# A change to a kernel

A Trainium2 kernel in raw Bass. Each change is traced through the code before it is run; then its result is given, and at the end why.

## The inputs

From the reference program:

~~~python
kernel_name = 'mk_prb_d1_jaxref_r8_9cd6d6'
~~~

The reference program's inputs, by name, type and shape:

~~~text
L0_attn_x: float32 [32, 256, 128]
L0_attn_W_x: float32 [256, 128]
L0_attn_b_x: float32 [256]
L0_attn_W_g: float32 [256, 128]
L0_attn_b_g: float32 [256]
L0_attn_conv_w: float32 [256, 1, 3]
L0_attn_conv_b: float32 [256]
L0_attn_A_raw: float32 [256, 16]
L0_attn_B_ssm: float32 [256, 16]
L0_attn_C_ssm: float32 [256, 16]
L0_attn_W_dt: float32 [256, 128]
L0_attn_b_dt: float32 [256]
L0_attn_W_out: float32 [128, 256]
L0_attn_b_out: float32 [128]
L0_attn_ln_g: float32 [128]
L0_attn_ln_b: float32 [128]
L0_ffn_W1: float32 [8, 128, 512]
L0_ffn_b1: float32 [8, 512]
L0_ffn_W2: float32 [8, 512, 128]
L0_ffn_b2: float32 [8, 128]
~~~

## The kernel

This version passes the check below. Parts that the changes do not touch are left out, as marked.

~~~python
from contextlib import ExitStack
import concourse.bass as bass
from concourse import mybir
ALU = mybir.AluOpType
ACT = mybir.ActivationFunctionType
AX_X = mybir.AxisListType.X
F32 = mybir.dt.float32
F32R = mybir.dt.float32r
BF16 = mybir.dt.bfloat16
I32 = mybir.dt.int32
U32 = mybir.dt.uint32
P = 128
Q = 32
NQ = P // Q
FT = 256
EPS = 1e-5
SOFT = 20.0
DT_MIN, DT_MAX = 0.001, 2.0
def ssm_moe_layer(nc, x, W_x, b_x, W_g, b_g, conv_w, conv_b, A_raw, B_ssm, C_ssm, W_dt, b_dt,
                  W_out, b_out, ln_g, ln_b, W1, b1, W2, b2, out):
    B, L, D = x.shape
    H, S = A_raw.shape
    E, _, DFF = W1.shape
    assert D == P and H % P == 0 and DFF % P == 0 and L % P == 0
    NTOK = B * L
    NT = NTOK // P
    HB = H // P
    KB = DFF // P
    NC = L // Q
    BC = B * NC
    CH = 512
    NCH = NTOK // CH
    TPC = CH // P
    NG = P // NQ
    NPAIR = HB * NG // 2
    PPB = NG // 2
    MAXT = (NTOK + E * (FT - 1)) // FT
    ROWS = (MAXT + 2) * FT
    PIECES = [0, NT // 8, NT // 2, NT]
    QT = len(PIECES) - 1
    NACT = [6, 16, 21]
    XT8 = NT // 8
    GB = 4
    NGATE = B // GB
    FH = FT // P
    NPM = 6
    AVF = 3
    NYP = 8
    with ExitStack() as ctx:
        def sb(name, shape, dt=F32):
            return ctx.enter_context(nc.sbuf_tensor(name, shape, dt))
        def sem(name):
            return ctx.enter_context(nc.semaphore(name))
        xs_dram = nc.dram_tensor("sorted_tokens", [ROWS, D], F32).ap()
        ys_dram = nc.dram_tensor("sorted_outputs", [ROWS, D], F32).ap()
        RA = sb("RA", [P, NTOK])
        RB = sb("RB", [P, HB, NTOK])
        RC = sb("RC", [P, HB, NTOK])
        XN = RA[:, :].rearrange("p (t d) -> p t d", d=D)
        UT = [RA[:, :].rearrange("p (g c) -> p g c", g=NG), RC[:, 0, :].rearrange("p (g c) -> p g c", g=NG)]
        YT = [RC[:, 1, :], RA[:, :]]
        INTRA = RB[:, 0, :].rearrange("p (g m) -> p g m", m=P)
        NGRP = HB * NG
        INJ = RB[:, 1, 0:NGRP * NQ * S].rearrange("p (g m) -> p g m", m=NQ * S)
        READ = RB[:, 1, NGRP * NQ * S:NGRP * NQ * S + NPAIR * P].rearrange("p (r m) -> p r m", m=P)
        RR = sb("RR", [P, 7 * CH], F32R)
        xh = [RR[:, s * CH:(s + 1) * CH] for s in range(2)]
        xl = [RR[:, (2 + s) * CH:(3 + s) * CH] for s in range(2)]
        PW = RR[:, 4 * CH:4 * CH + 2 * 3 * HB * P].rearrange("p (v j m) -> p v j m", v=2, m=P)
        W1h = [RR[:, o * DFF:(o + 1) * DFF] for o in (0, 1, 4)]
        W1l = [RR[:, o * DFF:(o + 1) * DFF] for o in (2, 3, 5)]
        XT = RR[:, 6 * DFF:6 * DFF + 2 * FT]
        XTF = sb("XTF", [P, FT])
        AR = sb("AR", [P, 11 * CH])
        xin = [AR[:, s * CH:(s + 1) * CH].rearrange("p (t d) -> p t d", d=D) for s in range(2)]
        mb = [AR[:, (2 + s) * CH:(3 + s) * CH] for s in range(2)]
        eb = [AR[:, (4 + s) * CH:(5 + s) * CH] for s in range(2)]
        junk = AR[:, 6 * CH:7 * CH]
        W2S = [AR[:, s * DFF:(s + 1) * DFF].rearrange("p (k d) -> p k d", k=KB) for s in range(3)]
        RAWX = sb("RAWX", [P, DFF])
        W1RAW = [AR[:, 3 * CH:4 * CH], AR[:, 9 * CH:10 * CH], AR[:, 10 * CH:11 * CH], RAWX[:, :]]
        def raw_slot(k):
            return k + 1 if k < 2 else 0 if k % 2 == 0 else 3
        def raw_loads(k):
            return sum(raw_slot(j) == raw_slot(k) for j in range(k + 1))
        HID = [AR[:, (4 + 2 * n) * CH:(6 + 2 * n) * CH].rearrange("p (k t) -> p k t", k=KB) for n in range(2)]
        XSIN = AR[:, 8 * CH:8 * CH + FT].rearrange("p (h d) -> p h d", h=FH)
        YSB = AR[:, 8 * CH + FT:9 * CH].rearrange("p (h d) -> p h d", h=FH)
        TG = AR[:, 9 * CH:11 * CH]
        identity = sb("identity", [P, P])
        vrows = sb("vrows", [8 + E * KB, P])
        VC = sb("VC", [P, 8 + E * KB])
# ... lines 93 to 120 left out
        posi = sb("posi", [P, NT], U32)
# ... lines 122 to 131 left out
        FST = [sb(f"FST{k}", [P, 8, 6]) for k in range(2)]
        fs = [[sb(f"fs{n}_{k}", [P, 8]) for n in range(5)] for k in range(3)]
        o = [0]
        def carve(region, n, dt=F32):
            a = region[:, o[0]:o[0] + n]
            o[0] += n
            return a if dt == F32 else a.bitcast(dt)
        RC1 = RC[:, 1, :]
        ZERO = carve(RC1, 10 * D)
        ST = carve(RC1, NT * 6).rearrange("p (t k) -> p t k", k=6)
        lt = [carve(RC1, NT) for _ in range(12)]
        xd = carve(RC1, 2 * NT).rearrange("p (t k) -> p t k", k=2)
        ti = carve(RC1, NT, I32)
        OH = carve(RC1, E * NT // 2, BF16)
        PI = carve(RC1, E * NT)
        PA = carve(RC1, E * NT)
        ONE = carve(RC1, E * NT)
        ULT = carve(RC1, P // 2, BF16)
        ONEB = carve(RC1, P // 2, BF16)
        e9 = carve(RC1, E + 1)
        ts9 = carve(RC1, E + 1)
        e8 = [carve(RC1, E) for _ in range(5)]
        e8i = carve(RC1, E, I32)
        WRAW = carve(RC1, (3 * HB + HB) * D).rearrange("p (j d) -> p j d", d=D)
        NS2 = HB * S * (Q + 1)
        o[0] = 0
        EX = carve(RC1, NS2).rearrange("p (b s j) -> p b s j", b=HB, s=S)
        ER = carve(RC1, HB * S * Q).rearrange("p (b s j) -> p b s j", b=HB, s=S)
        KP = carve(RC1, HB * (2 * Q - 1)).rearrange("p (b j) -> p b j", b=HB)
        TA = carve(RC1, HB * (Q + 1) * Q)
        TB = carve(RC1, HB * (Q + 1) * Q)
        D0 = [AR[:, 0:2 * BC], RAWX[:, :]]
        SX = [AR[:, 2 * (n + 1) * BC:2 * (n + 2) * BC] for n in range(2)]
        NDUO = NPAIR // 2
        DPB = PPB // 2
        TB8 = 8
        NB8 = NT // TB8
        TC = TB8 * D
        def batch(region, k):
            return region[:, k * TC:(k + 1) * TC].rearrange("p (t d) -> p t d", d=D)
        NAR = NB8 // 2
        GA = [batch(AR[:, 3 * CH:], n) for n in range(NAR)] + [batch(RB[:, 0, 0:NTOK // 2], n) for n in range(NB8 - NAR)]
        TH = NTOK // 4
        VV = [batch(RB[:, 1, o4:], k) for o4 in (0, 2 * TH, TH, 3 * TH) for k in range(2)]
        assert NB8 == 8 and NG * P == NTOK // 2 and NG * NQ * S == NTOK // 4 and PPB * P == NTOK // 4
        PS = ctx.enter_context(nc.psum_tensor("PS", [P, 8, 512], F32))
        ps = [PS[:, n, :] for n in range(8)]
        lng_b = lng[:, :].rearrange("p (o d) -> p o d", o=1).broadcast_to([P, TB8, D])
        def vpsum(n, t):
            return ps[(2 * n + t // 4) % 8][:, (t % 4) * D:(t % 4 + 1) * D]
# ... lines 182 to 205 left out
        s_zero = sem("zero_tile_ready")
        s_fill = sem("sorted_tokens_cleared")
        s_oh = sem("one_hot_ready")
        s_rank = sem("ranks_ready")
        s_bnd = sem("group_bounds_ready")
        s_pos = sem("positions_ready")
        s_scat = sem("tokens_scattered")
        s_xin = [sem(f"chunk_copied_{s}") for s in range(2)]
        s_xt = [sem(f"chunk_transposed_{s}") for s in range(2)]
        s_hi = [sem(f"chunk_high_ready_{s}") for s in range(2)]
        s_lo = [sem(f"chunk_low_ready_{s}") for s in range(2)]
        s_pr = [[sem(f"projected_{n}_{hb}") for hb in range(HB)] for n in ("dt", "u", "g")]
        s_min = [sem(f"clamped_ready_{hb}") for hb in range(HB)]
# ... lines 219 to 234 left out
        s_xs = sem("sorted_tile_loaded")
        s_tt = sem("sorted_tile_transposed")
        s_xtr = sem("sorted_tile_in_place")
        s_xlo = sem("sorted_tile_low_ready")
        s_m1 = [sem(f"expert_{n}_hidden") for n in "ab"]
# ... lines 240 to 267 left out
        ZR = 10
        XSR = ROWS // P
        NZ = -(-XSR // ZR)
        YR = (ROWS - NTOK) // P
# ... lines 272 to 282 left out
        NSMALL = len(small)
        def gate_cols(n):
            return slice(n * GB * L, (n + 1) * GB * L)
        def expert_bounds(eng):
            eng.wait_ge(s_bnd, 1)
            return [0] + [eng.value_load(tsi[0:1, e:e + 1], min_val=e, max_val=MAXT) for e in range(1, E + 1)]
        block = ctx.enter_context(nc.Block())
        @block.sync
        def _(sp):
            sp.sem_inc(s_yst, 16)
            for q in range(8):
                sp.dma_start(XN[:, q * XT8:(q + 1) * XT8, :], x_v[:, q * XT8:(q + 1) * XT8, :]).then_inc(s_x[q], 16)
            for dst, src in small:
                sp.dma_start(dst, src, allow_slow_non_contiguous=True).then_inc(s_small, 16)
            sp.wait_ge(s_zero, 1)
            for n in range(NZ):
                w = min(ZR, XSR - n * ZR) * D
                sp.dma_start(xs_z[:, n * ZR * D:n * ZR * D + w], ZERO[:, 0:w]).then_inc(s_fill, 16)
            sp.dma_start(ys_dram[NTOK:ROWS, :].rearrange("(p r) d -> p (r d)", p=P)[:, 0:ZR * D], ZERO).then_inc(s_fill, 16)
# ... lines 302 to 307 left out
            for s in range(2):
                sp.dma_start(xin[s], XN[:, s * TPC:(s + 1) * TPC, :]).then_inc(s_xin[s], 16)
            sp.wait_ge(s_nrm, QT)
            sp.wait_ge(s_nra, QT)
            with sp.Fori(1, NCH // 2) as i:
                for s in range(2):
                    sp.wait_ge(s_xt[s], i)
                    sp.dma_start(xin[s], XN[:, bass.ds((i * 2 + s) * TPC, TPC), :]).then_inc(s_xin[s], 16)
            def load_w1(k):
                sp.dma_start(W1RAW[raw_slot(k)], W1[k % E]).then_inc(s_w1[raw_slot(k)], 16)
            def load_w2(k):
                sp.dma_start(W2S[k % 3], W2[k % E].rearrange("(k p) d -> p k d", p=P)).then_inc(s_w2[k % 3], 16)
                sp.dma_start(b2s[:, k % 3, :], b2[k % E:k % E + 1, :].broadcast_to([P, D])).then_inc(s_w2[k % 3], 16)
            bounds = expert_bounds(sp)
            sp.wait_ge(s_scat, 16 * NT)
            sp.dma_start(XSIN, xs_v[0]).then_inc(s_xs, 16)
            for s in range(2):
                sp.wait_ge(s_xt[s], NCH // 2)
                load_w2(s)
            sp.wait_ge(s_tt, 1)
            sp.dma_start(XSIN, xs_v[1]).then_inc(s_xs, 16)
            for hb in range(HB):
                sp.wait_ge(s_exp[hb], NCH)
                sp.wait_ge(s_dte[hb], NCH)
            load_w1(2)
            load_w1(3)
            load_w2(2)
            for g in range(E):
                if 1 <= g < E - 1:
                    sp.wait_ge(s_m2, bounds[g])
                    load_w2(g + 2)
                if 1 <= g <= E - 3:
                    if g == 1:
                        sp.wait_ge(s_ws, 3)
                    else:
                        sp.wait_ge(s_wps, g - 1)
                    load_w1(g + 3)
                with sp.Fori(bounds[g], bounds[g + 1]) as i:
                    sp.wait_ge(s_tt, i + 2)
                    sp.dma_start(XSIN, xs_v[bass.ds(i + 2, 1)].rearrange("o p h d -> p (o h) d")).then_inc(s_xs, 16)
                    sp.wait_ge(s_yad, i + 1)
                    sp.dma_start(ys_v[bass.ds(i, 1)].rearrange("o p h d -> p (o h) d"), YSB).then_inc(s_yst, 16)
            for n in range(NB8):
                if n % (NB8 // 2) == 0:
                    sp.wait_ge(s_yps, PPB if n == 0 else NPAIR)
                sp.dma_start(VV[n], x_v[:, n * TB8:(n + 1) * TB8, :]).then_inc(s_xr[n], 16)
# ... lines 354 to 359 left out
            sp.wait_ge(s_out, 16 * NB8)
        @block.gpsimd
        def _(pool):
            nc.gpsimd.memset(ZERO, 0.0).then_inc(s_zero, 1)
            nc.gpsimd.iota(jv[:, :], [[1, Q + 1]], base=0, channel_multiplier=0,
                           allow_small_or_imprecise_dtypes=True).then_inc(s_jv, 1)
            nc.gpsimd.iota(jr[:, :], [[-1, Q]], base=Q - 1, channel_multiplier=0,
                           allow_small_or_imprecise_dtypes=True).then_inc(s_jv, 1)
            nc.gpsimd.memset(identity[:, :], 0.0).then_inc(s_const, 1)
            nc.gpsimd.memset(ULT, 1.0).then_inc(s_const, 1)
            nc.gpsimd.memset(cmask[:, :], 1.0).then_inc(s_const, 1)
            pool.wait_ge(s_const, 3)
            nc.gpsimd.affine_select(out=identity[:, :], in_=identity[:, :], compare_op=ALU.not_equal, fill=1.0, base=0,
                                    pattern=[[-1, P]], channel_multiplier=1).then_inc(s_const, 1)
            nc.gpsimd.affine_select(out=ULT, in_=ULT, compare_op=ALU.is_gt, fill=0.0, base=0,
                                    pattern=[[1, P]], channel_multiplier=-1).then_inc(s_const, 1)
            nc.gpsimd.affine_select(out=cmask[:, :].rearrange("p (b c) -> p b c", c=NC),
                                    in_=cmask[:, :].rearrange("p (b c) -> p b c", c=NC), compare_op=ALU.is_gt,
                                    fill=0.0, base=0, pattern=[[0, B], [1, NC]], channel_multiplier=0).then_inc(s_const, 1)
            for q in range(QT):
                pool.wait_ge(s_nmr, q + 1)
                for t in range(PIECES[q], PIECES[q + 1] - NACT[q]):
                    ins = nc.gpsimd.tensor_scalar(XN[:, t, :], XN[:, t, :], mean[:, t:t + 1], rstd[:, t:t + 1],
                                                  ALU.subtract, ALU.mult)
                ins.then_inc(s_nrm, 1)
            pool.wait_ge(s_nrm, QT)
            pool.wait_ge(s_nra, QT)
            pool.wait_ge(s_pos, 1)
            pool.wait_ge(s_fill, 16 * (NZ + 2))
            for t in range(NT):
                nc.gpsimd.indirect_dma_start(out=xs_dram, out_offset=bass.IndirectOffsetOnAxis(ap=posi[:, t:t + 1], axis=0),
                                             in_=XN[:, t, :], in_offset=None).then_inc(s_scat, 16)
            def low_part(i):
                pool.wait_ge(s_xtr, i + 1)
                nc.gpsimd.tensor_tensor(XT[:, FT:2 * FT], XTF[:, :], XT[:, 0:FT].bitcast(F32), ALU.subtract
                                        ).then_inc(s_xlo, 1)
            bounds = expert_bounds(pool)
            low_part(0)
            for g in range(E):
                pool.wait_ge(s_w2[g % 3], 32 * (g // 3 + 1))
                pool.wait_ge(s_w2[(g + 1) % 3], 32 * ((g + 1) // 3 + 1))
                if g >= 1:
                    pool.wait_ge(s_yad, bounds[g])
                nc.gpsimd.tensor_tensor(b2p[:, :], b2s[:, g % 3, :], b2s[:, (g + 1) % 3, :], ALU.add).then_inc(s_b2, 1)
                pool.wait_ge(s_b2, 3 * g + 1)
                nc.gpsimd.tensor_scalar(b2p[:, :], b2p[:, :], 0.5, 0.0, ALU.mult, ALU.add).then_inc(s_b2, 1)
                pool.wait_ge(s_b2, 3 * g + 2)
                pool.wait_ge(s_small, 16 * NSMALL)
                nc.gpsimd.tensor_tensor(b2p[:, :], b2p[:, :], lnb[:, :], ALU.add).then_inc(s_b2, 1)
                pool.wait_ge(s_b2, 3 * g + 3)
                if 1 <= g < E - 1:
                    k = g + 2
                    pool.wait_ge(s_m2, bounds[g])
                    pool.wait_ge(s_w1[raw_slot(k)], 16 * raw_loads(k))
                    nc.gpsimd.tensor_copy(W1h[k % 3], W1RAW[raw_slot(k)]).then_inc(s_wph, 1)
                    pool.wait_ge(s_wph, k - 2)
                    nc.gpsimd.tensor_tensor(W1l[k % 3], W1RAW[raw_slot(k)], W1h[k % 3].bitcast(F32), ALU.subtract
                                            ).then_inc(s_wps, 1)
                with pool.Fori(bounds[g], bounds[g + 1]) as i:
                    low_part(i + 1)
                    pool.wait_ge(s_ysb, i + 2)
                    nc.gpsimd.tensor_tensor(YSB, YSB, b2p[:, :].rearrange("p (o d) -> p o d", o=1).broadcast_to([P, FH, D]),
                                            ALU.add).then_inc(s_yad, 1)
            def gather(n):
                for t in range(TB8):
                    nc.gpsimd.indirect_dma_start(out=GA[n][:, t, :], out_offset=None, in_=ys_dram,
                                                 in_offset=bass.IndirectOffsetOnAxis(
                                                     ap=posi[:, n * TB8 + t:n * TB8 + t + 1], axis=0)).then_inc(s_gat[n], 16)
            def base(n):
                pool.wait_ge(s_gat[n], 16 * TB8)
                pool.wait_ge(s_xr[n], 16)
                nc.gpsimd.tensor_tensor(GA[n], GA[n], VV[n], ALU.add).then_inc(s_base, 1)
            pool.wait_ge(s_yst, bounds[E] * 16 + 16)
            pool.wait_ge(s_m2, bounds[E])
            pool.wait_ge(s_xs, bounds[E] * 16 + 32)
            pool.sem_inc(s_step, 1)
            pool.wait_ge(s_mat, 1)
            for n in range(NAR):
                gather(n)
            pool.wait_ge(s_yps, PPB)
            for n in range(NAR, NB8):
                gather(n)
                if n < NAR + 2:
                    base(2 * (n - NAR))
                    base(2 * (n - NAR) + 1)
            for n in range(NAR, NB8):
                base(n)
            pool.wait_ge(s_base, NB8)
            for n in range(NB8 - 1):
                if n < NPM:
                    pool.wait_ge(s_fn, n + 1)
                    if n >= AVF:
                        pool.wait_ge(s_fp, n - AVF + 1)
                    nc.gpsimd.tensor_tensor(VV[n], VV[n], lng_b, ALU.mult).then_inc(s_fg, 1)
                pool.wait_ge(s_fg, n + 1)
                nc.gpsimd.tensor_tensor(VV[n], VV[n], GA[n], ALU.add).then_inc(s_fo, 1)
        @block.scalar
        def _(act):
# ... lines 458 to 463 left out
            def quarter(q):
                act.wait_ge(s_lnv, q + 1)
                c = slice(PIECES[q], PIECES[q + 1])
                nc.scalar.activation(lt[5][:, c], lt[1][:, c], ACT.Ln, bias=epst).then_inc(s_act, 1)
                act.wait_ge(s_act, q + 1)
                nc.scalar.activation(rstd[:, c], lt[5][:, c], ACT.Exp, scale=-0.5).then_inc(s_lny, 1)
            def normalise(q):
                act.wait_ge(s_nmr, q + 1)
                for t in range(PIECES[q + 1] - NACT[q], PIECES[q + 1]):
                    ins = nc.scalar.activation(XN[:, t, :], XN[:, t, :], ACT.Identity, scale=rstd[:, t:t + 1],
                                               bias=nmr[:, t:t + 1])
                ins.then_inc(s_nra, 1)
# ... lines 476 to 480 left out
            for n in range(3 * HB):
                nc.scalar.activation(PW[:, 0, n, :], ps[n // 4][:, (n % 4) * P:(n % 4 + 1) * P], ACT.Copy).then_inc(s_wh, 1)
            normalise(QT - 1)
            def high(s, i):
                act.wait_ge(s_xt[s], i + 1)
                if not isinstance(i, int) or i:
                    act.wait_ge(s_pr[2][HB - 1], i * 2 + (s - 1))
                nc.scalar.activation(xh[s], ps[s], ACT.Copy).then_inc(s_hi[s], 1)
            def gate_input(c, odd):
                if odd:
                    act.wait_ge(s_pr[1][HB - 1], c + 1)
                    nc.scalar.activation(RB[:, HB - 1, bass.ds(c * CH, CH)], ps[4 + HB - 1], ACT.Identity,
                                         bias=bx[:, HB - 1:HB]).then_inc(s_ue[HB - 1], 1)
                for hb in range(HB):
                    act.wait_ge(s_pr[2][hb], c + 1)
                    nc.scalar.activation(RC[:, hb, bass.ds(c * CH, CH)], ps[6 + hb], ACT.Identity,
                                         bias=bg[:, hb:hb + 1]).then_inc(s_ge[hb], 1)
            def softplus(c, blocks=range(HB)):
                for hb in blocks:
                    act.wait_ge(s_min[hb], c + 1)
                    nc.scalar.activation(eb[hb], mb[hb], ACT.Exp).then_inc(s_exp[hb], 1)
                    act.wait_ge(s_exp[hb], c + 1)
                    nc.scalar.activation(eb[hb], eb[hb], ACT.Ln, bias=1.0, accum_out=acc1[:, hb, bass.ds(c, 1)]
                                         ).then_inc(s_ln[hb], 1)
# ... lines 505 to 510 left out
            act.wait_ge(s_vc, 1)
            bounds = expert_bounds(act)
            act.wait_ge(s_pos, 1)
            act.wait_ge(s_fill, 16 * (NZ + 2))
# ... lines 515 to 523 left out
            high(1, NCH // 2 - 1)
            gate_input(NCH - 3, True)
            softplus(NCH - 2)
            gate_input(NCH - 2, False)
            def high_weights(k):
                act.wait_ge(s_w1[raw_slot(k)], 16)
                nc.scalar.activation(W1h[k], W1RAW[raw_slot(k)], ACT.Copy).then_inc(s_wsh, 1)
            high_weights(0)
            softplus(NCH - 1, [0])
            gate_input(NCH - 1, True)
            high_weights(1)
            softplus(NCH - 1, [1])
            act.wait_ge(s_tt, 1)
            nc.scalar.activation(XTF[:, :], ps[0][:, 0:FT], ACT.Copy)
            nc.scalar.activation(XT[:, 0:FT], ps[0][:, 0:FT], ACT.Copy).then_inc(s_xtr, 1)
            nc.scalar.preload_act_table_set("sigmoid_and_others")
            NPIECE = HB * NGATE
            RCF = RC[:, :, :].rearrange("p b t -> p (b t)")
            def gate_piece(n):
                z = RCF[:, bass.ds(n * (GB * L), GB * L)]
                nc.scalar.activation(z, z, ACT.Sigmoid, scale=-1.0).then_inc(s_sig, 1)
            def place_tile(i):
                act.wait_ge(s_tt, i + 1)
                act.wait_ge(s_xlo, i)
                nc.scalar.activation(XTF[:, :], ps[4][:, 0:FT], ACT.Copy)
                nc.scalar.activation(XT[:, 0:FT], ps[4][:, 0:FT], ACT.Copy).then_inc(s_xtr, 1)
            for hb in range(HB):
                act.wait_ge(s_ge[hb], NCH)
                act.wait_ge(s_dte[hb], NCH)
                act.wait_ge(s_ln[hb], NCH)
            for g in range(E):
                if g == 2:
                    with act.If(bounds[2] < NPIECE):
                        with act.Fori(bounds[2], NPIECE) as n:
                            gate_piece(n)
                    nc.scalar.preload_act_table_set("natural_log_exp_and_others")
                    act.wait_ge(s_earg, 1)
                    nc.scalar.activation(EX, EX, ACT.Exp)
                    nc.scalar.activation(ER, ER, ACT.Exp).then_inc(s_eexp, 1)
                with act.Fori(bounds[g], bounds[g + 1]) as i:
                    for n in range(2):
                        e = (g + n) % E
                        for k in range(KB):
                            if k % 2 == 0:
                                act.wait_ge(s_m1[n], i * KB + (k + 2))
                            nc.scalar.activation(HID[n][:, k, :], ps[2 * n + k // 2][:, (k % 2) * FT:(k % 2 + 1) * FT],
                                                 ACT.Relu, bias=B1C[:, e, k:k + 1]).then_inc(s_re[n], 1)
                    place_tile(i + 1)
                    if g < 2:
                        with act.If(i < NPIECE):
                            gate_piece(nc.s_assert_within(i, 0, NPIECE - 1, skip_runtime_bounds_check_because="the If"))
                    act.wait_ge(s_m2, i + 1)
                    act.wait_ge(s_yst, i * 16 + 16)
                    for h in range(FH):
                        ins = nc.scalar.activation(YSB[:, h, :], ps[5 + h][:, 0:D], ACT.Copy, scale=0.5)
                    ins.then_inc(s_ysb, 1)
            def again(n):
                act.wait_ge(s_base, n + 1)
                for t in range(TB8):
                    ti_ = n * TB8 + t
                    ins = nc.scalar.activation(VV[n][:, t, :], VV[n][:, t, :], ACT.Identity, scale=rstd[:, ti_:ti_ + 1],
                                               bias=nmr[:, ti_:ti_ + 1])
                ins.then_inc(s_xa, 1)
            AHEAD = 4
            def decay(q):
                if q >= 2:
                    act.wait_ge(s_scan, q - 1)
                for k in range(2):
                    r = 2 * q + k
                    nc.scalar.activation(D0[q % 2][:, k * BC:(k + 1) * BC], cmask[:, :], ACT.Identity,
                                         scale=A32[:, r:r + 1]).then_inc(s_d0, 1)
# ... lines 595 to 597 left out
            for r in range(NPAIR):
# ... lines 599 to 602 left out
                nc.scalar.activation(UT[hb][:, 2 * rp:2 * rp + 2, :],
                                     PS[:, 2 + 2 * (r % 3):4 + 2 * (r % 3), 0:BC], ACT.Copy).then_inc(s_yev, 1)
                if r in (NPAIR - 9, NPAIR - 6):
                    again((r - NPAIR + 9) // 3)
            again(2)
            again(3)
            def apply(n):
                f = fs[n % 3]
                act.wait_ge(s_fr, n + 1)
                for t in range(TB8 if n < AVF else TB8 // 2):
                    ins = nc.scalar.activation(VV[n][:, t, :], vpsum(n, t), ACT.Identity,
                                               scale=f[3][:, t:t + 1], bias=f[4][:, t:t + 1])
                ins.then_inc(s_fn, 1)
# ... lines 616 to 627 left out
        def _(dve):
            count = [0]
            def link(ins):
                count[0] += 1
                ins.then_inc(s_dve, 1)
                dve.wait_ge(s_dve, count[0])
            V = nc.vector
# ... lines 635 to 644 left out
            def refine(v, y, a, b_):
                link(V.tensor_tensor(a, y, y, ALU.mult))
                link(V.tensor_tensor(b_, a, v, ALU.mult))
                link(V.tensor_scalar(a, b_, -0.5, 1.5, ALU.mult, ALU.add))
                link(V.tensor_tensor(y, y, a, ALU.mult))
            def variance(st, m, v, t1, t2):
                V.tensor_tensor(m, st[:, :, 1], st[:, :, 4], ALU.add)
                V.tensor_tensor(t1, st[:, :, 1], st[:, :, 4], ALU.subtract)
                link(V.tensor_tensor(v, st[:, :, 2], st[:, :, 5], ALU.add))
                link(V.scalar_tensor_tensor(t2, t1, 0.25, t1, ALU.mult, ALU.mult))
                V.tensor_scalar(m, m, 0.5, None, ALU.mult)
                link(V.scalar_tensor_tensor(t1, v, 1.0 / D, t2, ALU.mult, ALU.add))
            def statistics(q):
# ... lines 658 to 668 left out
                link(V.tensor_scalar(m, m, 0.5, None, ALU.mult))
                V.scalar_tensor_tensor(lt[1][:, c], lt[3][:, c], 1.0 / D, lt[2][:, c], ALU.mult, ALU.add).then_inc(s_lnv, 1)
            def scales(q):
                c = slice(PIECES[q], PIECES[q + 1])
                link(V.tensor_tensor(xd[:, c, :], XN[:, c, 0:2], mean[:, c].rearrange("p (t o) -> p t o", o=1).broadcast_to(
                    [P, PIECES[q + 1] - PIECES[q], 2]), ALU.subtract))
                dve.wait_ge(s_lny, q + 1)
                y, a, b_ = rstd[:, c], lt[7][:, c], lt[8][:, c]
                link(V.tensor_tensor(a, y, y, ALU.mult))
                link(V.scalar_tensor_tensor(b_, lt[1][:, c], EPS, a, ALU.add, ALU.mult))
                link(V.tensor_scalar(a, b_, -0.5, 1.5, ALU.mult, ALU.add))
                link(V.tensor_tensor(y, y, a, ALU.mult))
                V.scalar_tensor_tensor(nmr[:, c], mean[:, c], -1.0, rstd[:, c], ALU.mult, ALU.mult).then_inc(s_nmr, 1)
# ... lines 682 to 705 left out
            def low(s, i):
                dve.wait_ge(s_hi[s], i + 1)
                V.tensor_tensor(xl[s], ps[s], xh[s].bitcast(F32), ALU.subtract).then_inc(s_lo[s], 1)
            dve.wait_ge(s_wh, 3 * HB)
            for n in range(3 * HB):
# ... lines 711 to 727 left out
            link(V.tensor_tensor_scan(ts9[:, 1:E + 1], ONE[:, 0:E], nt, 0.0, ALU.mult, ALU.add))
            V.tensor_copy(tsi[:, :], ts9).then_inc(s_bnd, 1)
            link(V.scalar_tensor_tensor(pad, ts9[:, 0:E], float(FT), e9[:, 0:E], ALU.mult, ALU.subtract))
            PA3 = PA.rearrange("p (e t) -> p e t", e=E)
            link(V.tensor_tensor(PA3, pad.rearrange("p (e o) -> p e o", o=1).broadcast_to([P, E, NT]), PA3, ALU.subtract))
            link(V.tensor_tensor(PA, PA, OH, ALU.mult))
            link(V.tensor_reduce(lt[10], PA.rearrange("p (e t) -> p t e", e=E), AX_X, ALU.add))
            V.tensor_copy(posi[:, :], lt[10]).then_inc(s_pos, 1)
            V.tensor_copy(WoT[:, :, :].rearrange("p b d -> p (b d)"), ps[3][:, 2 * P:4 * P]).then_inc(s_wl, 1)
            dve.wait_ge(s_vt, 1)
# ... lines 738 to 740 left out
            for k in (0, 2):
                V.tensor_scalar(cwn[:, :, k], cw[:, :, k], -1.0, None, ALU.mult)
            V.tensor_scalar(cbn[:, :], cb, -1.0, None, ALU.mult)
            V.tensor_scalar(sv[:, :, :], Araw[:, :, :], SOFT, None, ALU.min).then_inc(s_asp, 1)
            link(V.tensor_scalar(sv2[:, :, :], Araw[:, :, :], SOFT, None, ALU.subtract))
            link(V.tensor_scalar(sv2[:, :, :], sv2[:, :, :], 0.0, None, ALU.max))
            def clamp(c, hb):
                dve.wait_ge(s_pr[0][hb], c + 1)
                if not isinstance(c, int) or c:
                    dve.wait_ge(s_exp[hb], c)
                V.scalar_tensor_tensor(mb[hb], ps[2 + hb], bdt[:, hb:hb + 1], softc.broadcast_to([P, CH]), ALU.add, ALU.min
                                       ).then_inc(s_min[hb], 1)
                dve.wait_ge(s_min[hb], c + 1)
                V.scalar_tensor_tensor(junk, ps[2 + hb], bdt[:, hb:hb + 1], mb[hb], ALU.add, ALU.subtract,
                                       accum_out=acc2[:, hb, bass.ds(c, 1)]).then_inc(s_dte[hb], 1)
            def split_low(k):
                dve.wait_ge(s_wsh, k + 1)
                V.tensor_tensor(W1l[k % 3], W1RAW[raw_slot(k)], W1h[k % 3].bitcast(F32), ALU.subtract).then_inc(s_ws, 1)
            def step(s, i, last=False):
                c = i * 2 + s
                clamp(c, 0)
                if not last:
                    low(1 - s, i + s)
                clamp(c, 1)
                if last:
                    split_low(0)
                for hb in range(HB - s):
                    dve.wait_ge(s_pr[1][hb], c + 1)
                    V.tensor_tensor(RB[:, hb, bass.ds(c * CH, CH)], ps[4 + hb], bx[:, hb:hb + 1].broadcast_to([P, CH]),
                                    ALU.add).then_inc(s_ue[hb], 1)
            step(0, 0)
            step(1, 0)
            with dve.Fori(1, NCH // 2 - 1) as i:
                step(0, i)
                step(1, i)
            step(0, NCH // 2 - 1)
            step(1, NCH // 2 - 1, last=True)
            split_low(1)
            bounds = expert_bounds(dve)
            for hb in range(HB):
                dve.wait_ge(s_dte[hb], NCH)
                dve.wait_ge(s_ln[hb], NCH)
                dve.wait_ge(s_ue[hb], NCH)
            V.tensor_reduce(dtv[:, :, 0], acc1[:, :, :], AX_X, ALU.add)
            link(V.tensor_reduce(dtv[:, :, 1], acc2[:, :, :], AX_X, ALU.add))
            link(V.tensor_tensor(dtv[:, :, 0], dtv[:, :, 0], dtv[:, :, 1], ALU.add))
            link(V.tensor_scalar(dtv[:, :, 0], dtv[:, :, 0], 1.0 / NTOK, DT_MIN, ALU.mult, ALU.max))
            link(V.tensor_scalar(dtv[:, :, 0], dtv[:, :, 0], DT_MAX, None, ALU.min))
            dve.wait_ge(s_asq, 2)
            link(V.tensor_tensor(Aneg[:, :, :], sv[:, :, :], sv2[:, :, :], ALU.add))
            link(V.tensor_scalar(Aneg[:, :, :], Aneg[:, :, :], -1.0, None, ALU.mult))
            for hb in range(HB):
                link(V.tensor_scalar(aval[:, hb, :], Aneg[:, hb, :], dtv[:, hb, 0:1], None, ALU.mult))
            def split_weights(k):
                dve.wait_ge(s_w1[raw_slot(k)], 16 * raw_loads(k))
                V.tensor_copy(W1h[k % 3], W1RAW[raw_slot(k)]).then_inc(s_wsh, 1)
                split_low(k)
            dve.wait_ge(s_ws, 2)
            for hb in range(HB):
                for n in range(NGATE):
                    c = gate_cols(n)
                    u, z = RB[:, hb, c], RC[:, hb, c]
                    u3 = u.rearrange("p (b l) -> p b l", l=L)
                    t3 = TG.rearrange("p (b l) -> p b l", l=L)
                    link(V.tensor_scalar(TG, u, cwn[:, hb, 1:2], cbn[:, hb:hb + 1], ALU.mult, ALU.add))
                    link(V.scalar_tensor_tensor(t3[:, :, 1:L], u3[:, :, 0:L - 1], cwn[:, hb, 0:1], t3[:, :, 1:L],
                                                ALU.mult, ALU.add))
                    link(V.scalar_tensor_tensor(t3[:, :, 0:L - 1], u3[:, :, 1:L], cwn[:, hb, 2:3], t3[:, :, 0:L - 1],
                                                ALU.mult, ALU.add))
                    dve.wait_ge(s_sig, hb * NGATE + n + 1)
                    link(V.tensor_tensor(TG, TG, z, ALU.mult))
                    link(V.tensor_tensor(z, u, TG, ALU.subtract))
                    if hb == 0 and n == 0:
                        dve.wait_ge(s_scat, 16 * NT)
                        dve.wait_ge(s_xin[0], 16 * NCH // 2)
                        dve.wait_ge(s_xin[1], 16 * NCH // 2)
                    w = GB * NC
                    link(V.transpose(UT[hb][:, :, n * w:(n + 1) * w].rearrange("p g c -> p c g"),
                                     z.rearrange("p (c i) -> p c i", i=Q)))
                    if hb == 0 and n == 0:
# ... lines 821 to 834 left out
            link(V.tensor_copy(bop[:, :], bo[:, :]))
            link(V.tensor_tensor(bor[:, :], bo[:, :], bop[:, :], ALU.subtract))
            V.tensor_copy(bop[Q:2 * Q, :], bor[Q:2 * Q, :])
            link(V.tensor_copy(bop[2 * Q:, :], bor[2 * Q:, :]))
            link(V.tensor_tensor(bor[2 * Q:, :], bor[2 * Q:, :], bop[2 * Q:, :], ALU.subtract))
            link(V.tensor_copy(bop[2 * Q:, :], bor[2 * Q:, :]))
            link(V.tensor_reduce(half4[:, :, :], identity[:, :].rearrange("p (q h s) -> p h q s", q=NQ, h=2), AX_X, ALU.add))
# ... lines 842 to 849 left out
            KT = TA[:, 0:HB * Q * S].rearrange("p (b j s) -> p b j s", b=HB, s=S)
# ... lines 851 to 857 left out
            TO = TA[:, 0:HB * Q * Q].rearrange("p (b i j) -> p b i j", b=HB, j=Q)
            TT = TB[:, 0:HB * Q * Q].rearrange("p (b g i) -> p b g i", b=HB, i=Q)
# ... lines 860 to 869 left out
            IE = TA[:, 0:HB * S * Q].rearrange("p (b s j) -> p b s j", b=HB, s=S)
            IT = TB[:, 0:HB * S * Q].rearrange("p (b g s) -> p b g s", b=HB, s=S)
# ... lines 872 to 882 left out
            RD = TA.rearrange("p (b i x) -> p b i x", b=HB, x=Q)
# ... lines 884 to 894 left out
            RT = TB.rearrange("p (r a i) -> p a r i", a=2, i=Q + 1)
# ... lines 896 to 903 left out
            link(V.tensor_tensor(A32[:, :], AP2[:, 0, :], AP2[:, 1, :], ALU.add))
            dve.wait_ge(s_re[0], bounds[E] * KB)
            for n in range(2):
                ins = V.memset(ps[n][:, :].rearrange("p (b c) -> p b c", c=NC)[:, :, 0], 0.0)
            ins.then_inc(s_mat, 1)
            def y_piece(hb, n):
                if n == 0:
                    dve.wait_ge(s_yev, (hb + 1) * PPB)
                w = BC // NYP
                V.transpose(YT[hb][:, n * w * Q:(n + 1) * w * Q].rearrange("p (c i) -> p c i", i=Q),
                            UT[hb][:, :, n * w:(n + 1) * w].rearrange("p g c -> p c g")).then_inc(s_ytr, 1)
            dve.wait_ge(s_m2, bounds[E])
            for q in range(NDUO):
                if q >= 2:
# ... lines 918 to 978 left out
        def _(pe):
            T = nc.tensor
# ... lines 981 to 986 left out
            R = 8 + E * KB
            T.transpose(ps[2][:, 0:R], vrows[:, :], identity[0:R, 0:R]).then_inc(s_vt, 1)
            pe.wait_ge(s_oh, 1)
            T.matmul(ps[6], ULT, OH, start=True, stop=True).then_inc(s_rank, 1)
            T.matmul(ps[7], ONEB, OH, start=True, stop=True).then_inc(s_rank, 1)
            def transpose_tile(i, bank):
                pe.wait_ge(s_xs, i * 16 + 16)
                for h in range(FH):
                    ins = T.transpose(ps[bank][:, h * P:(h + 1) * P], XSIN[:, h, :], identity[:, :])
                ins.then_inc(s_tt, 1)
            def transpose_chunk(s, i):
                pe.wait_ge(s_xin[s], (i + 1) * 16)
                if not isinstance(i, int) or i:
                    pe.wait_ge(s_lo[s], i)
                for t in range(TPC):
                    ins = T.transpose(ps[s][:, t * P:(t + 1) * P], xin[s][:, t, :], identity[:, :])
                ins.then_inc(s_xt[s], 1)
            def project(s, i, parts=range(3)):
                c = i * 2 + s
                pe.wait_ge(s_lo[s], i + 1)
                for j in parts:
                    free = (s_dte, s_ue, s_ge)[j]
                    for hb in range(HB):
                        if not isinstance(c, int) or c:
                            pe.wait_ge(free[hb], c)
                        n, bank = j * HB + hb, ps[2 + 2 * j + hb]
                        T.matmul(bank, PW[:, 0, n, :], xh[s], start=True, stop=False)
                        T.matmul(bank, PW[:, 0, n, :], xl[s], start=False, stop=False)
                        T.matmul(bank, PW[:, 1, n, :], xh[s], start=False, stop=True).then_inc(s_pr[j][hb], 1)
            pe.wait_ge(s_wl, 1)
            transpose_chunk(0, 0)
# ... lines 1018 to 1022 left out
            project(0, 0, [2])
            bounds = expert_bounds(pe)
            transpose_chunk(0, 1)
            project(1, 0)
            with pe.Fori(1, NCH // 2 - 1) as i:
                transpose_chunk(1, i)
                project(0, i)
                transpose_chunk(0, i + 1)
                project(1, i)
            i = NCH // 2 - 1
            transpose_chunk(1, i)
            project(0, i)
            project(1, i)
            transpose_tile(0, 0)
            for hb in range(HB):
                pe.wait_ge(s_dte[hb], NCH)
            for g in range(E):
                if g == 0:
                    pe.wait_ge(s_ws, 1)
                    pe.wait_ge(s_w2[0], 32)
                with pe.Fori(bounds[g], bounds[g + 1]) as i:
                    pe.wait_ge(s_xlo, i + 1)
                    for n in range(2):
                        slot = (g + n) % 3
# ... lines 1047 to 1050 left out
                        for k in range(KB):
                            bank = ps[2 * n + k // 2][:, (k % 2) * FT:(k % 2 + 1) * FT]
                            w = slice(k * P, (k + 1) * P)
                            T.matmul(bank, W1h[slot][:, w], XT[:, 0:FT], start=True, stop=False)
                            T.matmul(bank, W1h[slot][:, w], XT[:, FT:2 * FT], start=False, stop=False)
                            T.matmul(bank, W1l[slot][:, w], XT[:, 0:FT], start=False, stop=True).then_inc(s_m1[n], 1)
                    if g == 0:
                        pe.wait_ge(s_ue[0], NCH)
# ... lines 1059 to 1074 left out
            def inject(q):
                hb, dp = divmod(q, DPB)
                if q >= 2:
                    pe.wait_ge(s_scan, q - 1)
                for k in range(2):
                    for ab in range(2):
                        g = 4 * dp + 2 * k + ab
                        u = UT[hb][:, g, :].rearrange("p (b c) -> p b c", c=NC)[:, :, 0:NC - 1]
                        dst = ps[q % 2][64 * ab:64 * ab + 64, k * BC:(k + 1) * BC].rearrange(
                            "p (b c) -> p b c", c=NC)[:, :, 1:NC]
                        ins = T.matmul(dst, INJ[:, hb * NG + g, :], u, start=True, stop=True)
                ins.then_inc(s_inj, 1)
            def out_bank(r, ab):
                return ps[2 + 2 * (r % 3) + ab][:, 0:BC]
            inject(0)
            for q in range(NDUO):
# ... lines 1091 to 1093 left out
                for k in range(2):
# ... lines 1095 to 1097 left out
                    if r == 1:
                        pe.wait_ge(s_xtr, bounds[E] + 1)
                        pe.wait_ge(s_ysb, bounds[E] + 1)
                    for ab in range(2):
                        g = 4 * dp + 2 * k + ab
# ... lines 1103 to 1112 left out
            for n in range(NT // 4):
                pe.wait_ge(s_ytr, NYP + n * NYP // (NT // 4) + 1)
                pe.wait_ge(s_xa, n // 2 + 1)
                if n >= 8:
# ... lines 1117 to 1127 left out
_INS = ['x', 'W_x', 'b_x', 'W_g', 'b_g', 'conv_w', 'conv_b', 'A_raw', 'B_ssm', 'C_ssm', 'W_dt', 'b_dt', 'W_out', 'b_out',
        'ln_g', 'ln_b']
_INS = ['L0_attn_' + n for n in _INS] + ['L0_ffn_' + n for n in ('W1', 'b1', 'W2', 'b2')]
_OUTS = [((32, 256, 128), 'float32')]
def kernel(**inputs):
# ... lines 1133 to 1138 left out
    for name in _INS:
        a = _np.ascontiguousarray(inputs[name])
        arrays[f"in_{name}_dram"] = a
        args.append(nc.dram_tensor(f"in_{name}_dram", a.shape, _mybir.dt.from_np(a.dtype), kind="ExternalInput").ap())
    for i, (shape, dtype) in enumerate(_OUTS):
        dt = _mybir.dt.from_np(_np.dtype(dtype))
        args.append(nc.dram_tensor(f"out_{i}_dram", shape, dt, kind="ExternalOutput").ap())
# ... lines 1146 to 1150 left out
~~~

## The check

Each version is built for the chip and then run in the instruction-level simulator with its race detector on. The run must end, and the outputs must be finite and agree with the reference within bounds. A version can fail by a data race, a semaphore race, a deadlock, NaN or inf, wrong values, a read of memory that it has not written, or a refusal by the build. The simulator fills memory that was never written with NaN and refuses most reads of bytes that still belong to an earlier tile.

## Change 1, to the kernel above

~~~diff
--- before.py
+++ after.py
@@ -64,12 +64,17 @@
         INJ = RB[:, 1, 0:NGRP * NQ * S].rearrange("p (g m) -> p g m", m=NQ * S)
         READ = RB[:, 1, NGRP * NQ * S:NGRP * NQ * S + NPAIR * P].rearrange("p (r m) -> p r m", m=P)
         RR = sb("RR", [P, 7 * CH], F32R)
+        NSLOT = 4
+        iot = sb("iot", [P, 2 + E])
+        tile1, tile256, e64 = iot[:, 0:1], iot[:, 1:2], iot[:, 2:2 + E]
+        need = sb("need", [P, 1], I32)
+        needr = sb("needr", [1, MAXT + 2], I32)
         xh = [RR[:, s * CH:(s + 1) * CH] for s in range(2)]
         xl = [RR[:, (2 + s) * CH:(3 + s) * CH] for s in range(2)]
         PW = RR[:, 4 * CH:4 * CH + 2 * 3 * HB * P].rearrange("p (v j m) -> p v j m", v=2, m=P)
         W1h = [RR[:, o * DFF:(o + 1) * DFF] for o in (0, 1, 4)]
         W1l = [RR[:, o * DFF:(o + 1) * DFF] for o in (2, 3, 5)]
-        XT = RR[:, 6 * DFF:6 * DFF + 2 * FT]
+        XT = sb("XT", [P, 2 * FT], F32R)
         XTF = sb("XTF", [P, FT])
         AR = sb("AR", [P, 11 * CH])
         xin = [AR[:, s * CH:(s + 1) * CH].rearrange("p (t d) -> p t d", d=D) for s in range(2)]
@@ -209,7 +214,11 @@
         s_rank = sem("ranks_ready")
         s_bnd = sem("group_bounds_ready")
         s_pos = sem("positions_ready")
-        s_scat = sem("tokens_scattered")
+        s_scat = [sem(f"block_scattered_{n}") for n in range(NSLOT)]
+        s_ready = sem("blocks_scattered_in_order")
+        s_iot = sem("tile_numbers_ready")
+        s_need = sem("blocks_needed_ready")
+        s_needr = sem("blocks_needed_in_a_row")
         s_xin = [sem(f"chunk_copied_{s}") for s in range(2)]
         s_xt = [sem(f"chunk_transposed_{s}") for s in range(2)]
         s_hi = [sem(f"chunk_high_ready_{s}") for s in range(2)]
@@ -319,12 +328,18 @@
                 sp.dma_start(W2S[k % 3], W2[k % E].rearrange("(k p) d -> p k d", p=P)).then_inc(s_w2[k % 3], 16)
                 sp.dma_start(b2s[:, k % 3, :], b2[k % E:k % E + 1, :].broadcast_to([P, D])).then_inc(s_w2[k % 3], 16)
             bounds = expert_bounds(sp)
-            sp.wait_ge(s_scat, 16 * NT)
+            sp.wait_ge(s_need, 1)
+            sp.dma_start(needr[:, :], need[0:MAXT + 2, 0:1], allow_slow_non_contiguous=True).then_inc(s_needr, 16)
+            sp.wait_ge(s_needr, 16)
+            def wait_rows(i):
+                sp.wait_ge(s_ready, sp.value_load(needr[0:1, i], min_val=1, max_val=NT))
+            wait_rows(slice(0, 1))
             sp.dma_start(XSIN, xs_v[0]).then_inc(s_xs, 16)
             for s in range(2):
                 sp.wait_ge(s_xt[s], NCH // 2)
                 load_w2(s)
             sp.wait_ge(s_tt, 1)
+            wait_rows(slice(1, 2))
             sp.dma_start(XSIN, xs_v[1]).then_inc(s_xs, 16)
             for hb in range(HB):
                 sp.wait_ge(s_exp[hb], NCH)
@@ -344,6 +359,7 @@
                     load_w1(g + 3)
                 with sp.Fori(bounds[g], bounds[g + 1]) as i:
                     sp.wait_ge(s_tt, i + 2)
+                    wait_rows(bass.ds(i + 2, 1))
                     sp.dma_start(XSIN, xs_v[bass.ds(i + 2, 1)].rearrange("o p h d -> p (o h) d")).then_inc(s_xs, 16)
                     sp.wait_ge(s_yad, i + 1)
                     sp.dma_start(ys_v[bass.ds(i, 1)].rearrange("o p h d -> p (o h) d"), YSB).then_inc(s_yst, 16)
@@ -376,6 +392,9 @@
             nc.gpsimd.affine_select(out=cmask[:, :].rearrange("p (b c) -> p b c", c=NC),
                                     in_=cmask[:, :].rearrange("p (b c) -> p b c", c=NC), compare_op=ALU.is_gt,
                                     fill=0.0, base=0, pattern=[[0, B], [1, NC]], channel_multiplier=0).then_inc(s_const, 1)
+            for dst, pattern, base, step in ((tile1, [[0, 1]], 1, 1), (tile256, [[0, 1]], FT, FT), (e64, [[NT, E]], 0, 0)):
+                nc.gpsimd.iota(dst, pattern, base=base, channel_multiplier=step, allow_small_or_imprecise_dtypes=True
+                               ).then_inc(s_iot, 1)
             for q in range(QT):
                 pool.wait_ge(s_nmr, q + 1)
                 for t in range(PIECES[q], PIECES[q + 1] - NACT[q]):
@@ -386,15 +405,19 @@
             pool.wait_ge(s_nra, QT)
             pool.wait_ge(s_pos, 1)
             pool.wait_ge(s_fill, 16 * (NZ + 2))
-            for t in range(NT):
-                nc.gpsimd.indirect_dma_start(out=xs_dram, out_offset=bass.IndirectOffsetOnAxis(ap=posi[:, t:t + 1], axis=0),
-                                             in_=XN[:, t, :], in_offset=None).then_inc(s_scat, 16)
+            for t in range(NT + NSLOT):
+                if t >= NSLOT:
+                    pool.wait_ge(s_scat[t % NSLOT], 16 * (t // NSLOT))
+                    pool.sem_inc(s_ready, 1)
+                if t < NT:
+                    nc.gpsimd.indirect_dma_start(out=xs_dram, in_=XN[:, t, :], in_offset=None,
+                                                 out_offset=bass.IndirectOffsetOnAxis(ap=posi[:, t:t + 1], axis=0)
+                                                 ).then_inc(s_scat[t % NSLOT], 16)
             def low_part(i):
                 pool.wait_ge(s_xtr, i + 1)
                 nc.gpsimd.tensor_tensor(XT[:, FT:2 * FT], XTF[:, :], XT[:, 0:FT].bitcast(F32), ALU.subtract
                                         ).then_inc(s_xlo, 1)
             bounds = expert_bounds(pool)
-            low_part(0)
             for g in range(E):
                 pool.wait_ge(s_w2[g % 3], 32 * (g // 3 + 1))
                 pool.wait_ge(s_w2[(g + 1) % 3], 32 * ((g + 1) // 3 + 1))
@@ -416,10 +439,10 @@
                     nc.gpsimd.tensor_tensor(W1l[k % 3], W1RAW[raw_slot(k)], W1h[k % 3].bitcast(F32), ALU.subtract
                                             ).then_inc(s_wps, 1)
                 with pool.Fori(bounds[g], bounds[g + 1]) as i:
-                    low_part(i + 1)
                     pool.wait_ge(s_ysb, i + 2)
                     nc.gpsimd.tensor_tensor(YSB, YSB, b2p[:, :].rearrange("p (o d) -> p o d", o=1).broadcast_to([P, FH, D]),
                                             ALU.add).then_inc(s_yad, 1)
+                    low_part(i + 2)
             def gather(n):
                 for t in range(TB8):
                     nc.gpsimd.indirect_dma_start(out=GA[n][:, t, :], out_offset=None, in_=ys_dram,
@@ -529,13 +552,13 @@
                 act.wait_ge(s_w1[raw_slot(k)], 16)
                 nc.scalar.activation(W1h[k], W1RAW[raw_slot(k)], ACT.Copy).then_inc(s_wsh, 1)
             high_weights(0)
+            act.wait_ge(s_tt, 1)
+            nc.scalar.activation(XTF[:, :], ps[0][:, 0:FT], ACT.Copy)
+            nc.scalar.activation(XT[:, 0:FT], ps[0][:, 0:FT], ACT.Copy).then_inc(s_xtr, 1)
             softplus(NCH - 1, [0])
             gate_input(NCH - 1, True)
             high_weights(1)
             softplus(NCH - 1, [1])
-            act.wait_ge(s_tt, 1)
-            nc.scalar.activation(XTF[:, :], ps[0][:, 0:FT], ACT.Copy)
-            nc.scalar.activation(XT[:, 0:FT], ps[0][:, 0:FT], ACT.Copy).then_inc(s_xtr, 1)
             nc.scalar.preload_act_table_set("sigmoid_and_others")
             NPIECE = HB * NGATE
             RCF = RC[:, :, :].rearrange("p b t -> p (b t)")
@@ -577,6 +600,7 @@
                     for h in range(FH):
                         ins = nc.scalar.activation(YSB[:, h, :], ps[5 + h][:, 0:D], ACT.Copy, scale=0.5)
                     ins.then_inc(s_ysb, 1)
+            act.sem_inc(s_xtr, 1)
             def again(n):
                 act.wait_ge(s_base, n + 1)
                 for t in range(TB8):
@@ -756,18 +780,34 @@
             def split_low(k):
                 dve.wait_ge(s_wsh, k + 1)
                 V.tensor_tensor(W1l[k % 3], W1RAW[raw_slot(k)], W1h[k % 3].bitcast(F32), ALU.subtract).then_inc(s_ws, 1)
+            def low_tile(i):
+                dve.wait_ge(s_xtr, i + 1)
+                V.tensor_tensor(XT[:, FT:2 * FT], XTF[:, :], XT[:, 0:FT].bitcast(F32), ALU.subtract).then_inc(s_xlo, 1)
             def step(s, i, last=False):
                 c = i * 2 + s
                 clamp(c, 0)
                 if not last:
                     low(1 - s, i + s)
-                clamp(c, 1)
                 if last:
                     split_low(0)
+                    low_tile(0)
+                clamp(c, 1)
                 for hb in range(HB - s):
                     dve.wait_ge(s_pr[1][hb], c + 1)
                     V.tensor_tensor(RB[:, hb, bass.ds(c * CH, CH)], ps[4 + hb], bx[:, hb:hb + 1].broadcast_to([P, CH]),
                                     ALU.add).then_inc(s_ue[hb], 1)
+            dve.wait_ge(s_iot, 3)
+            sel, blk = lt[0][:, 0:2 * E].rearrange("p (k e) -> p k e", k=2), lt[3][:, 0:2]
+            V.tensor_scalar(gt, ts9[:, 0:E], tile1, None, ALU.is_lt)
+            link(V.tensor_scalar(qf, pad, -1.0, tile256, ALU.mult, ALU.add))
+            V.scalar_tensor_tensor(gt, ts9[:, 1:E + 1], tile1, gt, ALU.is_ge, ALU.mult)
+            link(V.tensor_tensor(qf, qf, e9[:, 1:E + 1], ALU.min))
+            V.tensor_tensor(sel[:, 0, :], gt, qf, ALU.mult)
+            link(V.tensor_tensor(sel[:, 1, :], gt, e64, ALU.mult))
+            link(V.tensor_reduce(blk, sel, AX_X, ALU.add))
+            link(V.scalar_tensor_tensor(PA, PI, blk[:, 0:1], ONE, ALU.is_lt, ALU.mult, accum_out=cnt[:, 0:1]))
+            link(V.tensor_scalar(cnt[:, 1:2], cnt[:, 0:1], blk[:, 1:2], 1.0, ALU.subtract, ALU.add))
+            V.tensor_scalar(need[:, :], cnt[:, 1:2], 1.0, None, ALU.max).then_inc(s_need, 1)
             step(0, 0)
             step(1, 0)
             with dve.Fori(1, NCH // 2 - 1) as i:
@@ -796,6 +836,7 @@
                 V.tensor_copy(W1h[k % 3], W1RAW[raw_slot(k)]).then_inc(s_wsh, 1)
                 split_low(k)
             dve.wait_ge(s_ws, 2)
+            low_tile(1)
             for hb in range(HB):
                 for n in range(NGATE):
                     c = gate_cols(n)
@@ -811,7 +852,7 @@
                     link(V.tensor_tensor(TG, TG, z, ALU.mult))
                     link(V.tensor_tensor(z, u, TG, ALU.subtract))
                     if hb == 0 and n == 0:
-                        dve.wait_ge(s_scat, 16 * NT)
+                        dve.wait_ge(s_ready, NT)
                         dve.wait_ge(s_xin[0], 16 * NCH // 2)
                         dve.wait_ge(s_xin[1], 16 * NCH // 2)
                     w = GB * NC
@@ -1032,8 +1073,8 @@
             i = NCH // 2 - 1
             transpose_chunk(1, i)
             project(0, i)
+            transpose_tile(0, 0)
             project(1, i)
-            transpose_tile(0, 0)
             for hb in range(HB):
                 pe.wait_ge(s_dte[hb], NCH)
             for g in range(E):
~~~

### Trace

1. Hunks, in diff order:
 - Tiles: adds `iot` [128, 2+E], `need` [128,1] int32 and `needr` [1, MAXT+2]; `XT` leaves `RR` for its own tile.
 - Semaphores: `s_scat` becomes four; adds `s_ready`, `s_iot`, `s_need`, `s_needr`.
 - sync: loads `needr` and waits per tile on `s_ready`.
 - gpsimd: three iotas; the scatter loop gets slots; `low_part(0)` goes; `low_part(i + 2)` goes to the end of a trip.
 - scalar: the tile-0 copies move up; `act.sem_inc(s_xtr, 1)` after the groups.
 - vector: `low_tile`, reordered last `step`, the `need` arithmetic, `low_tile(1)`, and the `s_ready` wait before `UT`.
 - tensor: `transpose_tile(0, 0)` moves before `project(1, i)`.

2. Sizes. `OH` has E*NT = 512 elements a partition, with NT = 64 and E = 8. FT = 256 gives MAXT = 10232//256 = 39. Growth is 2048 + 40 + 4 + 164 bytes, about 2.3 KB. The big tiles take 203776 bytes; many small ones are left out, so no total can be formed. A small risk stays.

3. Old `XT` was `RR[3072:3584]`, inside `PW` (2048 to 3584). Early tile placement would have overwritten weights still used by `project(1, i)`; the separate tile removes that overlap.

4. Scatter slots. At t=4, `s_scat[0]` must reach 16 before DMA 4 reuses slot 0; at t=35, slot 3 must reach 128; t=64..67 wait for 256, the sum of 16 DMAs per slot. Each slot has one DMA in flight, which is what the Trainium skill's DMA page asks (one semaphore per in-flight slot). `s_ready` counts in block order and ends at 64. `dve.wait_ge(s_ready, NT)` thus covers every scatter read of `XN` before `UT[0]` is written.

5. Is `need` right? Partition p is tile p. `gt` is 1 where ts9[e] < p+1 and ts9[e+1] >= p+1, the owning expert. `pad` is ts9[e]*256 - e9[e], so `qf` = (p+1)*256 - pad is the sorted rank at the tile's end, cut at e9[e+1]. The count of `PI` below it, less e*64, plus 1, is the number of blocks if `PI` is an inclusive running sum. `PI` is built in omitted lines. Tiles past bounds[E] get no expert: count 0, `need` 1. The last load is tile bounds[E]+1 <= 40, inside 41 entries.

6. Do the small vector operations see stale data? `gt` is written without a link, then a linked `qf` intervenes before `gt` is read; the same holds for `sel[:, 0, :]` before the reduce. The Trainium skill says the semaphore or one intervening vector operation removes that staleness. `s_need` rides on the operation that writes `need`.

7. The scratch lies in `RC[:, 1, :]`, which `gate_input` overwrites. Offsets: `ZERO` 0..1279, `ST` to 1663, `lt[0]` from 1664, `PI` 2880..3391, `ts9` near 4553. Chunk 0 covers only `ZERO`, and scalar waits for `s_fill`. Chunk 1 needs `project(1, 0)`, hence `low(1, 0)` in `step(0, 0)`, which follows the new arithmetic on vector. Chunks 3 and up come later still. `PA` and `lt` are scratch after `posi` is formed.

8. `needr`: destination [1,41], source [41,1], both SBUF, 41 single elements, far below the descriptor limit. Whether the builder accepts unlike shapes of equal count is not shown. sync waits for 16 before `value_load`. The iotas are SBUF writes by gpsimd, and `s_iot` 3 orders them. The loop variable `base` is rebound by `def base(n)` before that function is called.

9. Does reading tile i while other blocks scatter collide in DRAM? Tile i's rows all come from blocks below `need`, complete by `s_ready`; pending blocks write other rows, and fills precede the scatter. By real addresses this is disjoint. A tracker taking the whole `xs_dram` as target would object, but earlier concurrent scatters would then already overlap each other.

10. Early tile 0. `transpose_tile(0, 0)` writes `ps[0]`; `project(0, 15/2 -> last i=7)` already waited `s_lo[0]` 8, so the last vector read of `ps[0]` is done, and that followed scalar's read. Scalar's `s_tt` wait follows `gate_input(NCH - 2, False)`, which gives the `s_ge` that `project(1, 7)` needs. In the last `step`, `clamp(c, 0)` needs `project(1)`; `split_low(0)` needs `s_wsh` 1, `low_tile(0)` needs `s_xtr` 1, both issued by scalar before its wait on `s_min` 16. No cycle.

11. `s_xlo`: vector makes counts 1 and 2, gpsimd the rest. `low_part(2)` needs `s_xtr` 3, from `place_tile(2)`, which waits `s_xlo` 2. So the engines cannot swap. Each `place_tile` follows the `s_m1` waits of the previous tile, so `XT` has been read.

12. `low_tile(1)` waits for `place_tile(1)` in scalar trip 0. That trip uses weights 0 and 1, both ready at `s_ws` 2. `min_val=e` makes every group hold a tile, so trip 0 is group 0 and does not need `split_weights(2)` behind it.

13. Group borders: gpsimd's last trip b-1 of group g waits for `place_tile(b + 1)` in scalar trip b of group g+1. That needs weight g+2, split by gpsimd before its group g loop, or by vector for g=0. The block load for tile b+1 is issued in sync's trip b-1 before its `s_yad` wait. The YSB add precedes the new wait, so `s_yad` is already given. A middle trip i=20 waits for `s_xtr` 23, from scalar trip 21. No cycle.

14. End: `low_part(bounds[E] + 1)` needs `s_xtr` bounds[E]+2 = 1 + bounds[E] + 1, met by `act.sem_inc`. Could that increment replace `place_tile(bounds[E])`'s own? The Trainium skill says a trailing sequencer increment does not signal completion, so formally `low_part(bounds[E])` could start early. Between them lie the `s_m2` and `s_yst` waits and the `YSB` copies, but neither wait depends on that `s_xtr`. The affected low half is never multiplied: tile bounds[E] has no matmul. The tensor wait on `s_xtr` is followed by `s_ysb` bounds[E]+1, on a later scalar copy of the FIFO queue, so `ps[4]` stays protected. What remains is a possible report on `XTF` or on the semaphore.

15. Forecast: values and order hold in every printed line. The possible faults, strongest first, are the trailing `sem_inc`, the [1,41]/[41,1] DMA and SBUF space; none is certain. The riskiest new access is the `XSIN` load during the scatter, closed by `wait_rows` on in-order `s_ready`. A pass is the likelier outcome.

Verdict before the run: it passes the check (chance of passing: 63 in 100).

### Result

The version failed with a semaphore race.

~~~text
SemaphoreRace: Activation (I-2215) increments semaphore 189:sorted_tile_in_place from 38 to 39 and is not ordered after Pool (I-1252)'s wait for it >= 38, which can be met by Activation (I-2204) (incremented it to 38) and also by this update: on hardware the wait may pass after either.
~~~

## Trying a fix

Step 14 found it. 39 is the trailing `act.sem_inc(s_xtr, 1)`; 38 is Pool's `low_part(37)` wait, met by `place_tile(37)`, so `bounds[E]` is 37. A repair that keeps the increment must order 39 after Pool's wait or after the increment which that wait counts. Waiting on `s_xlo` does so, and also separates Pool's last two writes of `XT`.

~~~diff
--- before.py
+++ after.py
@@ -601,4 +601,5 @@
                         ins = nc.scalar.activation(YSB[:, h, :], ps[5 + h][:, 0:D], ACT.Copy, scale=0.5)
                     ins.then_inc(s_ysb, 1)
+            act.wait_ge(s_xlo, bounds[E] + 1)
             act.sem_inc(s_xtr, 1)
             def again(n):
~~~

Vector gives `s_xlo` counts 1 and 2; Pool trips 0 to 35 give 3 to 38. The new wait for 38 thus needs `low_part(37)`, whose own wait counts `place_tile(37)`, already issued, so no cycle forms. The extra increment follows that wait and its counted increment. Pool's last trip still receives 39. The remaining risk is a later fault the stop hid, in the scan, the gather or the final values; a pass is likelier. Chance of passing: 85 in 100.

The patched version passed the check.

The passing run confirms that the race on `s_xtr` is gone and that the check finds no other fault with its inputs; the patched version was not run on a chip. The patch cures the fault with a real ordering and gives up only some freedom: scalar now waits for `low_part(37)` before it goes on. The change stays whole, including Pool's last low part, whose result no printed matmul uses. No other printed place needs the same mend.

## Why change 1 failed

The deciding rule is that a wait must not be meetable by a later increment that is ordered neither after it nor after the increments it counts. The bare `act.sem_inc(s_xtr, 1)` is run by the sequencer, which waits only until the earlier copies are dispatched, so their place before it in the code does not order it after `place_tile(37)`'s increment. Inside the groups, the next increment of `s_xtr` comes from `place_tile(i + 1)`, whose own `s_xlo` wait orders it. The kernel before the change had no increment after the last `place_tile`.

The trace in hindsight. Step 14 reached the place: it asked whether the increment could replace `place_tile(bounds[E])`'s own and found that neither the `s_m2` nor the `s_yst` wait settles it. It then excused the finding because "The affected low half is never multiplied". That answers a question about values, while the check lists "a semaphore race" as a failure in itself. Seeing no scalar wait on `s_xlo` after the last `place_tile` would have made it certain.

Step 15 is therefore false in "values and order hold in every printed line", as far as order goes, and in calling no fault certain. Step 11 rightly closed ordering inside the loop, but did not ask what stands behind the last `place_tile`. The other suspects in step 15, the [1,41]/[41,1] transfer and SBUF space, are unchanged in the patched version and pass. The sizes and semaphore counts in steps 2, 4 and 13 recount correctly.

Step 12 says too much in "`min_val=e` makes every group hold a tile". The bound states only that `bounds[e]` is at least e, which gives group 0 a tile, so its conclusion about trip 0 stands. Two later bounds may still be equal under it. That each later group holds a tile, on which step 13 rests when it puts trip b in group g+1, depends on how the left-out lines form the tile counts.

To carry over. When a bare increment is appended so that a shifted consumer's last wait can pass, check each earlier wait on that semaphore, by any engine: the increment must be ordered after that wait, or after the increments which that wait counts. Unused data does not excuse it under this check.
